# A change to a kernel

A Trainium2 kernel in raw Bass. Each change is traced through the code before it is run; then its result is given, and at the end why.

## The inputs

From the reference program:

~~~python
kernel_name = 'mk_prb_d1_jaxref_r8_b3a478'
_drawn_inputs = setup_inputs
def setup_inputs(seed: int=0):
    np.random.seed(seed)
    _w = jnp.asarray
    def _L0_attn_setup():
        import jax, jax.numpy as jnp
        import numpy as np
        B, N, D_MODEL, H, D_HEAD = (1, 256, 128, 16, 64)
        A0, A1, LIM = (1.0, 1.0, 1.0)
        def _fastmax_causal_p1(q, k, v):
            qn = jnp.max(jnp.linalg.norm(q, axis=-1), axis=-1)[..., None, None]
            kn = jnp.max(jnp.linalg.norm(k, axis=-1), axis=-1)[..., None, None]
            q = LIM * q / qn
            k = LIM * k / kn
            n = q.shape[2]
            kv = jnp.cumsum(k[..., :, None] * v[..., None, :], axis=2)
            num = A0 * jnp.cumsum(v, axis=2) + A1 * jnp.einsum('bhnd,bhnde->bhne', q, kv)
            ksum = jnp.cumsum(k, axis=2)
            den = A0 * jnp.arange(1, n + 1, dtype=q.dtype) + A1 * jnp.einsum('bhnd,bhnd->bhn', q, ksum)
            return num / den[..., None]
        key = jax.random.key(seed)
        ks = jax.random.split(key, 6)
        s = 1.0 / np.sqrt(D_MODEL).astype(np.float32)
        return {'X': jax.random.normal(ks[0], (B, N, D_MODEL), jnp.float32), 'Wq': jax.random.normal(ks[1], (H * D_HEAD, D_MODEL), jnp.float32) * s, 'Wk': jax.random.normal(ks[2], (H * D_HEAD, D_MODEL), jnp.float32) * s, 'Wv': jax.random.normal(ks[3], (H * D_HEAD, D_MODEL), jnp.float32) * s, 'Wo': jax.random.normal(ks[4], (D_MODEL, H * D_HEAD), jnp.float32) * s, 'bo': jnp.zeros((D_MODEL,), jnp.float32)}
    _L0_attn_in = _L0_attn_setup()
    def _L0_ffn_setup():
        import jax, jax.numpy as jnp
        import numpy as np
        NUM_EXPERTS = 8
        TOP_K = 2
        B, T, D, F = (4, 256, 128, 352)
        key = jax.random.key(seed)
        ks = jax.random.split(key, 5)
        return {'x': jax.random.normal(ks[0], (B, T, D), dtype=jnp.float32), 'router_w': jax.random.normal(ks[1], (D, NUM_EXPERTS), dtype=jnp.float32) * 0.02, 'gate_proj': jax.random.normal(ks[2], (NUM_EXPERTS, D, F), dtype=jnp.float32) * 0.02, 'up_proj': jax.random.normal(ks[3], (NUM_EXPERTS, D, F), dtype=jnp.float32) * 0.02, 'down_proj': jax.random.normal(ks[4], (NUM_EXPERTS, F, D), dtype=jnp.float32) * 0.02}
    _L0_ffn_in = _L0_ffn_setup()
    _d = {'L0_attn_X': _L0_attn_in['X'], 'L0_attn_Wq': _L0_attn_in['Wq'], 'L0_attn_Wk': _L0_attn_in['Wk'], 'L0_attn_Wv': _L0_attn_in['Wv'], 'L0_attn_Wo': _L0_attn_in['Wo'], 'L0_attn_bo': _L0_attn_in['bo'], 'L0_ffn_router_w': _L0_ffn_in['router_w'], 'L0_ffn_gate_proj': _L0_ffn_in['gate_proj'], 'L0_ffn_up_proj': _L0_ffn_in['up_proj'], 'L0_ffn_down_proj': _L0_ffn_in['down_proj']}
    _x0 = _d['L0_attn_X']
    _d['L0_attn_X'] = jax.random.normal(jax.random.fold_in(jax.random.key(seed), 1), (8, 1024, 128), dtype=_x0.dtype)
    del _x0
    return _d
def setup_inputs(seed=0):
    import zlib
    import numpy as np
    out = dict(_drawn_inputs(seed))
    spreads = {'L0_attn_bo': (0.0, 0.42)}
    factors = {'L0_ffn_router_w': 8.0,
     'L0_ffn_gate_proj': 8.0,
     'L0_ffn_up_proj': 8.0,
     'L0_ffn_down_proj': 8.0,
     'L0_attn_Wq': 8.0,
     'L0_attn_Wk': 8.0}
    for name, (base, spread) in spreads.items():
        noise = np.random.default_rng([zlib.crc32(name.encode()), seed]).standard_normal(out[name].shape)
        drawn = base * np.exp(spread * noise) if base else spread * noise
        out[name] = jnp.asarray(drawn.astype(out[name].dtype))
    for name, factor in factors.items():
        out[name] = (out[name] * factor).astype(out[name].dtype)
    return out
~~~

## The kernel

This version passes the check below. Parts that the changes do not touch are left out, as marked.

~~~python
import concourse.bass as bass
from concourse import mybir
from contextlib import ExitStack
B, N, D = 8, 1024, 128
H, DH = 16, 64
E, F = 8, 352
P = 128
C = B * N // P
CB = N // P
Q, HQ = 4, H // 4
U = 8
VE = D + 1
K2 = 2
TILES = K2 * C + E
SLOTS = (TILES + 2) * P
ROW = D + 4
# ... lines 17 to 22 stand in the diff
def build(nc, x, wq, wk, wv, wo, bo, rw, gate, up, down, out):
    f32, f32r, bf16 = mybir.dt.float32, mybir.dt.float32r, mybir.dt.bfloat16
    i32, u32 = mybir.dt.int32, mybir.dt.uint32
    ALU, ACT, AX = mybir.AluOpType, mybir.ActivationFunctionType, mybir.AxisListType
    xs_d = nc.dram_tensor("sorted_tokens", (SLOTS, ROW), f32, kind="Internal").ap()
    ys_d = nc.dram_tensor("expert_rows", (K2 * B * N + SPARE * P, D), f32, kind="Internal").ap()
    ctx = ExitStack()
    with ctx:
        at = [nc.sbuf_base]
        def place(name, shape, dt=f32, size=4):
            n = size
            for d in shape[1:]:
                n *= d
            t = nc.alloc_sbuf_tensor_at(name, shape, dt, offset=at[0])
            at[0] += -(-n // 32) * 32
            return t
        at[0] = -(-at[0] // 32) * 32
        xa = place("xa", [P, C + 3, D])
# ... lines 41 to 47 left out
        xTh, xTl = place("xTh", [P, 2, 2 * P], f32r), place("xTl", [P, 2, 2 * P], f32r)
        ident = place("ident", [P, P])
# ... lines 50 to 56 stand in the diff
        Mt = place("Mt", [P, 2, D])
        Wx = place("Wx", [P, H, VE])
        cc = place("cc", [P, B + 1, H])
        slot = place("slot", [P, C, K2], i32)
        meta = place("meta", [P, C, K2, 2])
# ... lines 62 to 64 left out
        sidx = place("sidx", [P, 2, K2], i32)
        pay = place("pay", [P, 2, K2, ROW])
# ... lines 67 to 72 stand in the diff
        sq = place("sq", [P, 4, 512])
        ssq = place("ssq", [P, C, 2 * H])
        mx = place("mx", [P, B, 2 * H])
        mxa = place("mxa", [P, B, 2 * H])
        ra, rb = place("ra", [P, B, 2 * H]), place("rb", [P, B, 2 * H])
# ... lines 78 to 80 left out
        oh = place("oh", [P, K2, C, E])
        ohb = place("ohb", [P, K2, C, E], bf16, 2)
        pre = place("pre", [P, K2 * C, E])
        posn = place("posn", [P, K2 * C, E])
        slf = place("slf", [P, K2 * C])
        m1, m2, mm = place("m1", [P, C]), place("m2", [P, C]), place("mm", [P, C])
        wtop = place("wtop", [P, K2, C])
# ... lines 88 to 92 left out
        ge = place("ge", [P, TILES, E])
        tef = place("tef", [P, TILES])
# ... lines 95 to 101 stand in the diff
        xh, xl = place("xh", [P, 4, D], f32r), place("xl", [P, 4, D], f32r)
        zf = place("zf", [P, 2, HQ, P])
        Gf = place("Gf", [P, D])
        Gh, Gl = place("Gh", [P, 2, D], f32r), place("Gl", [P, 2, D], f32r)
        rden = place("rden", [P, Q, 2, 2])
        acc = place("acc", [P, 2, HQ, D])
# ... lines 108 to 116 stand in the diff
        wdi = place("wdi", [P, RT], i32)
        sl = place("sl", [P, 2, F])
        act_ = place("act_", [P, 2, FT * P])
        aT = place("aT", [P, 2, FT, P])
# ... lines 121 to 129 stand in the diff
        sems = {}
        def sem(name):
            sems[name] = ctx.enter_context(nc.semaphore(name))
            return sems[name]
        phase = sem("phase")
        s_pass = sem("s_pass")
        x_in, w_in, bo_in = [sem(f"x_in{n}") for n in range(8)], [sem(f"w_in{n}") for n in range(5)], sem("bo_in")
        s_ctr = sem("s_ctr")
        s_const, s_pool = sem("s_const"), sem("s_pool")
        s_tr, s_trh, s_trl = sem("s_tr"), sem("s_trh"), sem("s_trl")
        s_late, s_lateh, s_bs = sem("s_late"), sem("s_lateh"), sem("s_bs")
        s_stat, s_chain, s_rt, s_sqrt = sem("s_stat"), sem("s_chain"), sem("s_rt"), sem("s_sqrt")
        n_xn, n_xT, n_xTh, n_xTl = sem("n_xn"), sem("n_xT"), sem("n_xTh"), sem("n_xTl")
        n_qk, n_sq, n_red, n_lg, n_lc = sem("n_qk"), sem("n_sq"), sem("n_red"), sem("n_lg"), sem("n_lc")
        s_mx, s_all = sem("s_mx"), sem("s_all")
        r_oh, r_cnt = sem("r_oh"), sem("r_cnt")
        z_tail, z_out, c_xn, c_idx = sem("z_tail"), sem("z_out"), sem("c_xn"), sem("c_idx")
        c_out = [sem("c_out0"), sem("c_out1")]
        a_u, a_s, a_z, a_Y, a_G, a_xT = (sem(f"a_{n}") for n in ("u", "s", "z", "Y", "G", "xT"))
# ... lines 149 to 163 stand in the diff
        def start_ahead(eng, *pairs, spare=0):
            for s, n in pairs:
                eng.sem_inc(s, n * AHEAD - spare)
        def barrier(eng, n):
            eng.drain().then_inc(phase, 1)
            eng.wait_ge(phase, 5 * n)
# ... lines 170 to 175 left out
        FREED = {"u": (e_ul, U), "s": (e_Am, 4), "z": (e_z, 4), "G": (e_G, 1), "x": (e_xTl, 1)}
        def wide(kind, r, k=0):
            return bank[JOBS.index((kind, r, k)) % 4]
        def wait_wide(eng, p, kind, r, k=0):
            j = JOBS.index((kind, r, k)) - 4
# ... lines 181 to 185 left out
        LATE = [("M", n) for n in range(4)] + [("o", n) for n in range(2)] + [("W", n) for n in range(4)]
# ... lines 187 to 191 left out
        def _(sp):
            for n, (t, src) in enumerate(((wqn, wq), (wkn, wk))):
                sp.dma_start(t[:], src.rearrange("(t p) d -> p t d", p=P)).then_inc(w_in[n], 16)
            for n in range(8):
                sp.dma_start(xa[:, 1 + n * CB:1 + (n + 1) * CB, :],
                             x[n].rearrange("(c p) d -> p c d", p=P)).then_inc(x_in[n], 16)
            sp.dma_start(wvn[:], wv.rearrange("(t p) d -> p t d", p=P)).then_inc(w_in[2], 16)
# ... lines 199 to 204 stand in the diff
            sp.wait_ge(z_tail, 16)
# ... lines 206 to 219 stand in the diff
            with sp.Fori(0, TILES // RT) as i4:
                for r in range(RT):
                    i = i4 * RT + r
                    sp.wait_ge(f_xT, ev(1, i - 3))
# ... lines 224 to 238 stand in the diff
            start_ahead(pool, (e_y, 1), spare=1)
            for t in o_out:
                pool.sem_inc(t, 16)
# ... lines 242 to 244 left out
            pool.memset(onesf[:], 1.0).then_inc(s_pool, 1)
            pool.memset(before[:], 1.0).then_inc(s_pool, 1)
            pool.memset(ones[:], 1.0).then_inc(s_pool, 1)
            pool.memset(cc[:, B, :], 1.0).then_inc(s_pool, 1)
# ... lines 249 to 254 stand in the diff
            pool.affine_select(out=causal[:], in_=causal[:], compare_op=ALU.is_ge, fill=0.0,
                               base=0, pattern=[[1, P]], channel_multiplier=-1).then_inc(s_const, 1)
# ... lines 257 to 264 left out
            pool.iota(blank[:, :, DST], pattern=[[P, SPARE]], base=K2 * B * N, channel_multiplier=1,
                      allow_small_or_imprecise_dtypes=True).then_inc(s_const, 1)
            pool.iota(dump[:], pattern=[[0, 1]], base=K2 * B * N, channel_multiplier=1).then_inc(s_const, 1)
            pool.iota(meta[:, :, :, 0], pattern=[[P, C], [B * N, K2]], base=0, channel_multiplier=1,
                      allow_small_or_imprecise_dtypes=True).then_inc(s_const, 1)
            pool.wait_ge(s_const, 9)
            for n in range(2):
                for r in range(RT):
                    pool.indirect_dma_start(ys_d, bass.IndirectOffsetOnAxis(ap=dump[:], axis=0),
                                            blank[:, 0, 0:D], None).then_inc(f_sc[r], 16)
                    pool.wait_ge(f_sc[r], 16 * (n + 1))
# ... lines 276 to 282 stand in the diff
                                   cc[:, bass.ds(b, 1), hs].rearrange("p a h -> p (a h)").unsqueeze(2).broadcast_to([P, 2, D]),
                                   ALU.mult).then_inc(s_Mt, 1)
# ... lines 285 to 293 stand in the diff
                pool.sem_inc(s_pass, 1)
                pool.tensor_copy(sidx[:, s, :], slot[:, bass.ds(c, 1), :].rearrange("p a k -> p (a k)")).then_inc(c_idx, 1)
                pool.tensor_copy(pay[:, s, :, D:D + 2], meta[:, bass.ds(c, 1)].rearrange("p a k m -> p (a k) m")).then_inc(c_idx, 1)
                pool.wait_ge(c_idx, 2 * c + 2)
                pool.sem_inc(s_pass, 1)
                for k in range(K2):
                    pool.indirect_dma_start(
                        xs_d, bass.IndirectOffsetOnAxis(ap=sidx[:, s, k:k + 1], axis=0),
                        pay[:, s, k, :], None).then_inc(c_out[s], 16)
            def scores_lo(c, q):
                pool.wait_ge(e_Ah, ev(4, c, q))
                pool.tensor_tensor(Al[:, q], Am[:, q % 2], Ah[:, q], ALU.subtract).then_inc(e_Al, 1)
            def x_lo(c, r):
                pool.wait_ge(e_xh, ev(1, c))
                pool.tensor_tensor(xl[:, r % 4], xn[:, r % 4], xh[:, r % 4], ALU.subtract).then_inc(e_xl, 1)
            def y_add(c, s):
                pool.wait_ge(e_y, ev(1, c - 1))
                pool.wait_ge(e_Y, ev(4, c, 3))
                pool.tensor_tensor(ysum[:], acc[:, s, 0:2], acc[:, s, 2:4], ALU.add).then_inc(e_sum, 1)
                pool.wait_ge(e_sum, AHEAD + c + 2)
                pool.tensor_tensor(xa[:, bass.ds(c + 1, 1), :].rearrange("p a d -> p (a d)"),
                                   ysum[:, 0], ysum[:, 1], ALU.add).then_inc(e_y, 1)
            def attend_pair(p, pr, b, bp, half):
                A = 2 * p
                scores_lo(A, 0)
                scale_M(b + 1, 1 - bp, 4 * half + 2 * pr)
# ... lines 320 to 324 left out
                x_lo(A + 2, 2 * pr + 2)
                scores_lo(A + 1, 0)
                x_lo(A + 3, 2 * pr + 3)
                scores_lo(A + 1, 1)
                scatter(A + 1, 1)
                scores_lo(A + 1, 2)
# ... lines 331 to 343 stand in the diff
                    b = b2 * 2 + bp
                    with pool.Fori(0, CB // 4) as half:
                        for pr in range(2):
                            attend_pair(b * (CB // 2) + half * 2 + pr, pr, b, bp, half)
            y_add(C - 1, 1)
# ... lines 349 to 355 stand in the diff
                    pool.wait_ge(f_sc[r], 16 * (i4 + 2))
                    pool.wait_ge(f_wd, ev(1, i))
                    pool.sem_inc(s_pass, 1)
# ... lines 359 to 361 left out
                    pool.sem_inc(s_pass, 1)
                    pool.indirect_dma_start(ys_d, bass.IndirectOffsetOnAxis(ap=wdi[:, r:r + 1], axis=0),
                                            yt[:, r, :], None).then_inc(f_sc[r], 16)
# ... lines 365 to 375 stand in the diff
                        (e_xn, 1), (e_xh, 1), (e_xTh, 1), (f_xTh, 1), (f_sl, 1))
            start_ahead(act, (e_z, 4), (f_yt, 1), spare=2)
            place_of = {"q": 0, "k": 1024}
            for j, (kind, n) in enumerate(SETUP):
                act.wait_ge(s_tr, j + 1)
                o = place_of[kind] + 512 * n
                act.activation(WNh[:, o:o + 512], bank[j][:], ACT.Copy).then_inc(s_trh, 1)
            act.wait_ge(s_stat, 1)
            act.activation(t64[:, 1, :], t64[:, 0, :], ACT.Sqrt).then_inc(s_sqrt, 1)
            act.wait_ge(s_stat, 2)
            act.wait_ge(s_pool, 13)
            def normalised(dst, c, shift):
                return act.activation(dst, xa[:, bass.ds(c + 1, 1), :].rearrange("p a d -> p (a d)"), ACT.Identity,
                                      scale=rstd[:, bass.ds(c + 1, 1)], bias=shift[:, bass.ds(c + 1, 1)])
# ... lines 390 to 392 left out
            def xT_norms(c, s):
                act.wait_ge(n_xT, ev(1, c))
                act.wait_ge(n_lg, ev(1, c - 2))
                act.activation(xTh[:, s, 0:P], bank[4 + s][:, 0:P], ACT.Copy)
                act.activation(xTf[:, s, :], bank[4 + s][:, 0:P], ACT.Copy).then_inc(n_xTh, 1)
            xn_norms(0, 0)
            xT_norms(0, 0)
            with act.Fori(0, C // 2) as c2:
                for s in range(2):
                    c = c2 * 2 + s
                    xn_norms(c + 1, 1 - s)
                    for j in range(4):
# ... lines 405 to 421 stand in the diff
            def for_scatter(c, s, p):
                act.wait_ge(c_out[s], 16 * K2 * p)
# ... lines 424 to 429 left out
            def x_hi(c, r):
                act.wait_ge(e_xn, ev(1, c))
                act.wait_ge(a_z, ev(4, c - 4, 3))
                act.activation(xh[:, r % 4], xn[:, r % 4], ACT.Copy).then_inc(e_xh, 1)
            def transposed(c, r):
                act.wait_ge(a_xT, ev(1, c))
                act.activation(xTh[:, r // 2 % 2, P * (r % 2):P * (r % 2) + P], wide("x", 2 + r % 2)[:, 0:P],
                               ACT.Copy).then_inc(e_xTh, 1)
            def u_hi(p, g):
                act.wait_ge(a_u, ev(U, p, g))
# ... lines 440 to 442 left out
            def scores_hi(c, q):
                act.wait_ge(e_Am, ev(4, c, q))
                act.wait_ge(a_z, ev(4, c - 1, q))
                act.activation(Ah[:, q], Am[:, q % 2], ACT.Copy).then_inc(e_Ah, 1)
            def z_out_(c, r, q):
                act.wait_ge(a_z, ev(4, c, q))
                act.wait_ge(a_Y, ev(4, c, q - 2) if q >= 2 else ev(4, c - 1, q + 2))
                act.activation(zf[:, q % 2], wide("z", r, q)[:].rearrange("p (h i) -> p h i", i=P), ACT.Copy).then_inc(e_z, 1)
# ... lines 451 to 492 left out
            with act.Fori(0, C // 4) as c4:
                for pr in range(2):
                    attend_pair(c4 * 2 + pr, pr)
# ... lines 496 to 504 stand in the diff
                act.activation(xtTh[:, s, :], bank[0][:, 0:P], ACT.Copy).then_inc(f_xTh, 1)
            def result(i, r, s, uses):
                act.wait_ge(f_y, ev(1, i))
                act.wait_ge(f_sc[r], 16 * uses)
                act.activation(yt[:, r, :], bank[6 + s][:, 0:D], ACT.Copy, scale=wd[:, r, 1:2]).then_inc(f_yt, 1)
            act.preload_act_table(ACT.Silu)
            tile_hi(0, 0)
            with act.Fori(0, TILES // RT) as i4:
                for r in range(RT):
# ... lines 514 to 517 left out
                    act.activation(sl[:, s, :], bank[1 + s][:, 0:F], ACT.Silu).then_inc(f_sl, 1)
                    result(i - 2, (r - 2) % RT, s, i4 + 2 if r >= 2 else i4 + 1)
# ... lines 520 to 528 stand in the diff
        def _(dve):
            start_ahead(dve, (n_xTl, 1), (n_red, 4), (n_lc, 1), (e_ul, U), (e_Am, 4), (e_G, 1), (e_Gs, 1),
                        (e_xTl, 1), (f_xTl, 1), (f_wd, 1), (f_act, 1), (o_b, 1))
            start_ahead(dve, (e_r, 4), (e_Y, 4), spare=3)
            start_ahead(dve, (f_aTc, 1), spare=1)
            links = [0]
            def link(ins):
                links[0] += 1
                ins.then_inc(s_chain, 1)
                dve.wait_ge(s_chain, links[0])
            def rsqrt(dst, val, root, tmp):
                link(dve.reciprocal(dst, root))
                link(dve.tensor_tensor(tmp, dst, dst, ALU.mult))
                link(dve.tensor_tensor(tmp, tmp, val, ALU.mult))
                link(dve.tensor_scalar(tmp, tmp, -0.5, 1.5, ALU.mult, ALU.add))
                link(dve.tensor_tensor(dst, dst, tmp, ALU.mult))
            def centre(n, t):
                dve.wait_ge(w_in[n], 16)
                link(dve.tensor_reduce(wmean[:, n, :], t[:], AX.X, ALU.add))
                link(dve.tensor_scalar(wmean[:, n, :], wmean[:, n, :], 1.0 / D, None, ALU.mult))
                dve.tensor_tensor(t[:], t[:], wmean[:, n, :].unsqueeze(2).broadcast_to([P, 8, D]),
                                  ALU.subtract).then_inc(s_ctr, 1)
            centre(0, wqn)
            centre(1, wkn)
            for n in range(B + 1):
                if n < B:
                    dve.wait_ge(x_in[n], 16)
                    for c in range(n * CB, n * CB + CB):
                        dve.bn_stats(eqw[:, c, 0:6], xa[:, c + 1, :]).then_inc(s_bs, 1)
                if n > 0:
                    dve.wait_ge(s_bs, n * CB)
                    for c in range((n - 1) * CB, n * CB):
                        links[0] += 1
                        dve.bn_aggr(mv[:, c, :], eqw[:, c, 0:6]).then_inc(s_chain, 1)
            dve.wait_ge(s_chain, links[0])
            dve.tensor_scalar(t64[:, 0, :], mv[:, :, 1], EPS, None, ALU.add).then_inc(s_stat, 1)
            place_of = {"q": 0, "k": 1024}
            for j, (kind, n) in enumerate(SETUP):
# ... lines 567 to 578 stand in the diff
            xTl_norms(0, 0)
            with dve.Fori(0, C // 2) as c2:
                for s in range(2):
                    c = c2 * 2 + s
                    for j in range(4):
                        dve.wait_ge(n_sq, ev(4, c, j))
# ... lines 585 to 591 stand in the diff
            dve.wait_ge(n_red, ev(4, C - 1, 3))
            dve.wait_ge(n_lc, ev(1, C - 1))
            dve.tensor_reduce(mx[:], ssq[:].rearrange("p (b c) h -> p b h c", b=B), AX.X, ALU.max).then_inc(s_mx, 1)
            bc = [P, C, E]
            link(dve.tensor_reduce(m1[:], L[:], AX.X, ALU.max))
            def first_of(best, src, k):
                link(dve.tensor_tensor(eqw[:], src[:], best[:].unsqueeze(2).broadcast_to(bc), ALU.is_equal))
                link(dve.tensor_tensor(eqw[:], eqw[:], ord8[:].unsqueeze(1).broadcast_to(bc), ALU.mult))
                link(dve.tensor_reduce(slf[:, 0:C], eqw[:], AX.X, ALU.max))
                link(dve.tensor_tensor(oh[:, k], ord8[:].unsqueeze(1).broadcast_to(bc),
                                       slf[:, 0:C].unsqueeze(2).broadcast_to(bc), ALU.is_equal))
# ... lines 603 to 608 stand in the diff
            link(dve.tensor_reduce(m2[:], L2[:], AX.X, ALU.max))
            first_of(m2, L2, 1)
            dve.tensor_tensor(mm[:], m2[:], m1[:], ALU.subtract).then_inc(s_rt, 1)
            dve.wait_ge(s_sqrt, 3)
            link(dve.tensor_scalar(m1[:], mm[:], 1.0, None, ALU.add))
# ... lines 614 to 628 stand in the diff
            link(dve.tensor_single_scalar(cnti[:], cnti[:], 7, ALU.logical_shift_right))
            link(dve.tensor_copy(til[:], cnti[:]))
            link(dve.tensor_tensor_scan(endt[:], onesf[:, 0:E], til[:], 0.0, ALU.mult, ALU.add))
            link(dve.tensor_tensor(base[:], endt[:], til[:], ALU.subtract))
# ... lines 633 to 638 stand in the diff
                link(dve.tensor_tensor(posn[:, kc], posn[:, kc], bank[k][:].rearrange("p (c e) -> p c e", e=E), ALU.add))
            link(dve.tensor_tensor(posn[:], posn[:], base[:].unsqueeze(1).broadcast_to([P, K2 * C, E]), ALU.add))
            link(dve.tensor_tensor(posn[:], posn[:], oh[:].rearrange("p k c e -> p (k c) e"), ALU.mult))
            link(dve.tensor_reduce(slf[:], posn[:], AX.X, ALU.add))
            link(dve.tensor_copy(slot[:].rearrange("p c k -> p k c"), slf[:].rearrange("p (k c) -> p k c", k=K2)))
            link(dve.tensor_tensor(ge[:], iot[:].unsqueeze(2).broadcast_to([P, TILES, E]),
                                   endt[:].unsqueeze(1).broadcast_to([P, TILES, E]), ALU.is_ge))
            link(dve.tensor_reduce(tef[:], ge[:], AX.X, ALU.add))
            link(dve.tensor_scalar(tef[:], tef[:], float(E - 1), None, ALU.min))
# ... lines 648 to 661 stand in the diff
                dve.tensor_tensor(xTl[:, r // 2 % 2, t], wide("x", 2 + r % 2)[:, 0:P],
                                  xTh[:, r // 2 % 2, t], ALU.subtract).then_inc(e_xTl, 1)
            def u_lo(p, g):
                dve.wait_ge(e_uh, ev(U, p, g))
                dve.scalar_tensor_tensor(ul[:, g].rearrange("p h i -> p (h i)"), wide("u", 0, g)[:], 1.0 / D,
                                         uh[:, g].rearrange("p h i -> p (h i)"), ALU.add, ALU.subtract).then_inc(e_ul, 1)
            def mask(c, s, q):
                dve.wait_ge(a_s, ev(4, c, q))
                dve.wait_ge(e_Al, ev(4, c, q - 2) if q >= 2 else ev(4, c - 1, q + 2))
                dve.tensor_tensor(Am[:, q % 2], wide("s", s, q)[:].rearrange("p (h i) -> p h i", i=P),
                                  causal[:].unsqueeze(1).broadcast_to([P, HQ, P]), ALU.mult).then_inc(e_Am, 1)
            def ys(q):
                return ybank[q % 2][:, :, 0:2 * VE].rearrange("p b (h e) -> p b h e", e=VE)
# ... lines 675 to 677 left out
            def weigh(c, s, q):
# ... lines 679 to 681 left out
                else:
# ... lines 683 to 692 stand in the diff
                dve.wait_ge(a_G, ev(1, c))
                dve.tensor_tensor(Gf[:], wide("G", s)[:, 0:D], Gf[:], ALU.add).then_inc(e_G, 1)
            def G_split(c, s):
                dve.wait_ge(e_G, ev(1, c))
                dve.wait_ge(a_z, ev(4, c - 1, 3))
                dve.tensor_copy(Gh[:, 1 - s], Gf[:]).then_inc(s_gh, 1)
                dve.wait_ge(s_gh, c + 1)
# ... lines 700 to 705 stand in the diff
                        p = b * (CB // 2) + half * 2 + pr
# ... lines 707 to 745 left out
                dve.wait_ge(e_Gs, ev(1, b * CB + CB))
                for t in (Gf[:], Gh[:, 0].bitcast(f32), Gl[:, 0].bitcast(f32)):
                    last = dve.memset(t, 0.0)
                last.then_inc(s_new, 1)
                dve.wait_ge(s_new, b + 2)
# ... lines 751 to 753 left out
            barrier(dve, 2)
            dve.memset(act_[:], 0.0).then_inc(f_ms, 1)
            dve.memset(wd[:], 0.0).then_inc(f_ms, 1)
# ... lines 757 to 763 stand in the diff
            def tile_meta(i, r):
# ... lines 765 to 767 left out
            def hidden_out(i, s):
                dve.wait_ge(f_aT, ev(1, i))
                dve.wait_ge(f_y, ev(1, i - 2))
                dve.tensor_copy(aT[:, s].rearrange("p t i -> p (t i)"), bank[5][:, 0:FT * P]).then_inc(f_aTc, 1)
# ... lines 772 to 774 left out
            with dve.Fori(0, TILES // RT) as i4:
                for r in range(RT):
# ... lines 777 to 782 left out
                    dve.wait_ge(f_aT, ev(1, i - 2))
# ... lines 784 to 798 stand in the diff
                        (a_xT, 1), (f_xT, 1), (f_g, 1), (f_u, 1))
# ... lines 800 to 809 left out
            def transpose4(dst, kind, n):
                for i in range(4):
                    last = pe.transpose(dst[:, P * i:P * i + P], natural[kind][:, 4 * n + i, :], ident[:])
                return last
            for j, (kind, n) in enumerate(SETUP):
                transpose4(bank[j], kind, n).then_inc(s_tr, 1)
# ... lines 816 to 823 left out
            with pe.Fori(0, C // 2) as c2:
                for s in range(2):
                    c = c2 * 2 + s
                    pe.wait_ge(n_xTl, ev(1, c))
                    for j in range(4):
# ... lines 829 to 835 stand in the diff
            pe.wait_ge(n_sq, ev(4, C - 1, 3))
            pe.wait_ge(w_in[3], 16)
            pe.wait_ge(s_ctr, 3)
            for j, (kind, n) in enumerate(LATE):
# ... lines 840 to 842 left out
                if kind == "o":
                    last = transpose4(dst, "o", n)
                else:
                    if kind == "W":
                        pe.wait_ge(s_lateh, 6)
                    left, right = (wqn, wkn) if kind == "M" else (wvn, WoT)
# ... lines 849 to 853 left out
            pe.wait_ge(s_lateh, len(LATE))
            pe.wait_ge(r_oh, 2)
            pe.wait_ge(n_sq, ev(4, C - 1, 3))
            for k in range(K2):
# ... lines 858 to 860 left out
            barrier(pe, 1)
# ... lines 862 to 866 left out
            def u(p, pr, b, bp, g):
                wait_wide(pe, p, "u", 0, g)
# ... lines 869 to 875 stand in the diff
                pe.wait_ge(e_ul, ev(U, p, 2 * q + 1))
                t = slice(P * s, P * s + P)
                split3(wide("s", s, q)[:].rearrange("p (h i) -> p h i", i=P), xTh[:, pr, t], xTl[:, pr, t],
                       uh[:, 2 * q:2 * q + 2, :, t].rearrange("p g h i -> p (g h) i"),
                       ul[:, 2 * q:2 * q + 2, :, t].rearrange("p g h i -> p (g h) i")).then_inc(a_s, 1)
            def z(p, r, x_slot, q, b=None, last=False):
# ... lines 882 to 886 left out
                if r >= 0:
                    pe.wait_ge(e_xl, ev(1, c))
                    pe.wait_ge(e_Gs, ev(1, c))
                if b is not None:
                    pe.wait_ge(s_new, b + 1)
# ... lines 892 to 897 left out
                split3(dst, xh[:, x_slot], xl[:, x_slot], Ah[:, q], Al[:, q], start=False).then_inc(a_z, 1)
# ... lines 899 to 951 left out
            pe.wait_ge(s_dummy, 12)
# ... lines 953 to 963 left out
            barrier(pe, 2)
            pe.wait_ge(f_ms, 3)
            pe.wait_ge(f_wl, E)
            pe.wait_ge(f_dn, 32 * E)
# ... lines 968 to 972 left out
            def gate_up(i, s, ex, g, free, done):
# ... lines 974 to 976 left out
                split3(bank[1 + 2 * g + s][:, 0:F], xtTh[:, s, :], xtTl[:, s, :], wh, wl).then_inc(done, 1)
# ... lines 978 to 1009 left out
            barrier(pe, 3)
# ... lines 1011 to 1027 left out
~~~

## The check

Each version is built for the chip and then run in the instruction-level simulator with its race detector on. The run must end, and the outputs must be finite and agree with the reference within bounds. A version can fail by a data race, a semaphore race, a deadlock, NaN or inf, wrong values, a read of memory that it has not written, or a refusal by the build. The simulator fills memory that was never written with NaN and refuses most reads of bytes that still belong to an earlier tile. The race detector takes semaphore waits and drains, with what follows from them, as order. Queue order serves between TensorE's matmuls and transposes, except in the row-tile case below; on another engine it does not order a compute instruction's write after an earlier compute instruction's read, whatever the distance. It also counts as data races, when nothing orders them, two engines on one PSUM bank and 32-partition quadrant, reads included; two matmuls from different row tiles of one tiling mode into one bank and quadrant; and two Pool instructions in which different Q7 cores both read or both write the same 16 partitions, the cores being counted from each operand's start partition. A wait on an engine's compute instruction covers its earlier compute instructions. Most reads of SBUF or PSUM bytes last written under another tensor's name are refused, padding included.

## Change 1, to the kernel above

~~~diff
--- before.py
+++ after.py
@@ -17,6 +17,7 @@
 DST, WGT = D, D + 1
 SPARE = 2 * E + 1
 RT = 8
+OB = 4
 FT = 3
 AHEAD = 8
 EPS = 1e-5
@@ -50,7 +51,6 @@
         causal = place("causal", [P, P])
         before = place("before", [P, P], bf16, 2)
         ones = place("ones", [P, P], bf16, 2)
-        onesf = place("onesf", [P, P])
         blank = place("blank", [P, SPARE, ROW])
         bob = place("bob", [P, D])
         Mf = place("Mf", [P, H, D])
@@ -67,6 +67,7 @@
         shared = at[0]
         WNh, WNl = place("WNh", [P, 2 * H * DH], f32r), place("WNl", [P, 2 * H * DH], f32r)
         rwf = place("rwf", [P, E])
+        onesf = place("onesf", [P, P])
         WoT = place("WoT", [P, 8, D])
         xTf = place("xTf", [P, 2, P])
         wqn, wkn, wvn, won = (place(n, [P, 8, D]) for n in ("wqn", "wkn", "wvn", "won"))
@@ -95,7 +96,7 @@
         padf = place("padf", [P, E])
         end1 = at[0]
         at[0] = shared
-        Mh, Ml = place("Mh", [P, 2, H, D], f32r), place("Ml", [P, 2, H, D], f32r)
+        Mh, Ml = zip(*((place(f"Mh{n}", [P, H, D], f32r), place(f"Ml{n}", [P, H, D], f32r)) for n in range(2)))
         uh, ul = place("uh", [P, U, 2, 2 * P], f32r), place("ul", [P, U, 2, 2 * P], f32r)
         Am = place("Am", [P, 2, HQ, P])
         Ah, Al = place("Ah", [P, Q, HQ, P], f32r), place("Al", [P, Q, HQ, P], f32r)
@@ -108,9 +109,7 @@
         ysum = place("ysum", [P, 2, D])
         end2 = at[0]
         at[0] = shared
-        guf = place("guf", [P, 2, 2, F])
         guh, gul = place("guh", [P, E, 2, F], f32r), place("gul", [P, E, 2, F], f32r)
-        dn = place("dn", [P, E, FT, D])
         xt = place("xt", [P, RT, ROW])
         xtTh, xtTl = place("xtTh", [P, 2, P], f32r), place("xtTl", [P, 2, P], f32r)
         wd = place("wd", [P, RT, 2])
@@ -121,9 +120,14 @@
         yt = place("yt", [P, RT, D])
         end3 = at[0]
         at[0] = shared
-        er = place("er", [P, 2, K2, CB, D])
-        ot = place("ot", [P, 2, CB, D])
-        assert max(end1, end2, end3, at[0]) <= nc.sbuf_usable_end, (end1, end2, end3, at[0])
+        er = place("er", [P, OB, K2, CB, D])
+        ot = place("ot", [P, OB, CB, D])
+        end4 = at[0]
+        top = nc.sbuf_usable_end // 32 * 32 - 4 * E * (2 * F + FT * D)
+        at[0] = top
+        gu = place("gu", [P, E, 2, F])
+        dn = place("dn", [P, E, FT, D])
+        assert max(end1, end2, end3, end4) <= top and at[0] <= nc.sbuf_usable_end, (end1, end2, end3, end4, top)
         bank = [ctx.enter_context(nc.psum_tensor(f"bank{n}", [P, 512], f32)) for n in range(4)]
         ybank = [ctx.enter_context(nc.psum_tensor(f"ybank{n}", [P, 2, 512], f32)) for n in range(2)]
         bank += [ybank[n][:, m] for n in range(2) for m in range(2)]
@@ -149,15 +153,16 @@
         e_uh, e_ul, e_Am, e_Ah, e_Al, e_z, e_r, e_Y, e_sum, e_y, e_G, e_Gs, e_xn, e_xh, e_xl, e_xTh, e_xTl, e_M = (
             sem(f"e_{n}") for n in ("uh", "ul", "Am", "Ah", "Al", "z", "r", "Y", "sum", "y", "G", "Gs",
                                     "xn", "xh", "xl", "xTh", "xTl", "M"))
+        s_cc, s_pad = sem("s_cc"), sem("s_pad")
         s_Mt, s_Mh, s_gh, s_new, s_dummy = sem("s_Mt"), sem("s_Mh"), sem("s_gh"), sem("s_new"), sem("s_dummy")
-        f_w, f_wh, f_wl = [sem("f_w0"), sem("f_w1")], sem("f_wh"), sem("f_wl")
+        f_w, f_wh, f_wl = sem("f_w"), sem("f_wh"), sem("f_wl")
         f_dn, f_dz = sem("f_dn"), sem("f_dz")
         f_xt, f_sc = [sem(f"f_xt{n}") for n in range(RT)], [sem(f"f_sc{n}") for n in range(RT)]
         f_xT, f_xTh, f_xTl, f_wd, f_wi, f_g, f_u, f_sl, f_act, f_aT, f_aTc, f_y, f_yt = (
             sem(f"f_{n}") for n in
             ("xT", "xTh", "xTl", "wd", "wi", "g", "u", "sl", "act", "aT", "aTc", "y", "yt"))
-        o_in, o_out = [sem("o_in0"), sem("o_in1")], [sem("o_out0"), sem("o_out1")]
-        o_a, o_b, o_h = sem("o_a"), sem("o_b"), sem("o_h")
+        o_in, o_out = [sem(f"o_in{n}") for n in range(OB)], [sem(f"o_out{n}") for n in range(OB)]
+        o_a, o_b = sem("o_a"), sem("o_b")
         f_ms = sem("f_ms")
         def ev(n, c, k=0):
             return n * (c + AHEAD) + k + 1
@@ -199,6 +204,12 @@
             sp.dma_start(won[:], wo.rearrange("o (t d) -> o t d", d=D)).then_inc(w_in[3], 16)
             sp.dma_start(rwf[:], rw).then_inc(w_in[4], 16)
             sp.dma_start(bob[:], bo.rearrange("(a d) -> a d", a=1).broadcast_to([P, D])).then_inc(bo_in, 16)
+            sp.dma_start(gu[:, :, 0, :], gate.rearrange("e d f -> d e f")).then_inc(f_w, 16)
+            sp.dma_start(gu[:, :, 1, :], up.rearrange("e d f -> d e f")).then_inc(f_w, 16)
+            sp.wait_ge(f_dz, 1)
+            for e in range(E):
+                sp.dma_start(dn[:, e, 0:2, :], down[e, 0:256, :].rearrange("(t p) d -> p t d", p=P)).then_inc(f_dn, 16)
+                sp.dma_start(dn[0:F - 256, e, 2, :], down[e, 256:F, :]).then_inc(f_dn, 16)
             sp.wait_ge(s_const, 7)
             sp.dma_start(xs_d[(K2 * C + 1) * P:SLOTS, :].rearrange("(t p) d -> p t d", p=P),
                          blank[:, E:SPARE, :]).then_inc(z_tail, 16)
@@ -206,14 +217,6 @@
             sp.wait_ge(bo_in, 16)
             barrier(sp, 1)
             barrier(sp, 2)
-            sp.wait_ge(f_dz, 1)
-            for e in range(E):
-                if e >= 2:
-                    sp.wait_ge(f_wl, e - 1)
-                sp.dma_start(guf[:, e % 2, 0, :], gate[e]).then_inc(f_w[e % 2], 16)
-                sp.dma_start(guf[:, e % 2, 1, :], up[e]).then_inc(f_w[e % 2], 16)
-                sp.dma_start(dn[:, e, 0:2, :], down[e, 0:256, :].rearrange("(t p) d -> p t d", p=P)).then_inc(f_dn, 16)
-                sp.dma_start(dn[0:F - 256, e, 2, :], down[e, 256:F, :]).then_inc(f_dn, 16)
             def load_tile(i, r):
                 sp.dma_start(xt[:, r, :], xs_d[bass.ds((i + 1) * P, P), :]).then_inc(f_xt[r], 16)
             load_tile(0, 0)
@@ -224,15 +227,15 @@
                     sp.wait_ge(f_wd, ev(1, i - 3))
                     load_tile(i + 1, (r + 1) % RT)
             barrier(sp, 3)
-            with sp.Fori(0, B // 2) as b2:
-                for s in range(2):
-                    b = b2 * 2 + s
-                    sp.wait_ge(o_b, ev(1, b - 2))
+            with sp.Fori(0, B // OB) as b4:
+                for s in range(OB):
+                    b = b4 * OB + s
+                    sp.wait_ge(o_b, ev(1, b - OB))
                     for k in range(K2):
                         sp.dma_start(er[:, s, k], ys_d[bass.ds((b + B * k) * N, N), :].rearrange("(c p) d -> p c d", p=P)
                                      ).then_inc(o_in[s], 16)
-            for s in range(2):
-                sp.wait_ge(o_out[s], 16 * (B // 2 + 1))
+            for s in range(OB):
+                sp.wait_ge(o_out[s], 16 * (B // OB + 1))
         @block.gpsimd
         def _(pool):
             start_ahead(pool, (e_M, U), (e_Al, 4), (e_xl, 1), (e_sum, 1), (o_a, 1), (f_wi, 1))
@@ -249,6 +252,7 @@
             for t in (xa[:, 0, :], xa[:, C + 1:C + 3, :], rstd[:, C + 1:C + 3], nmr[:, C + 1:C + 3], nmr1[:, C + 1:C + 3],
                       pay[:, :, :, D + 2:ROW]):
                 pool.memset(t, 0.0).then_inc(s_pool, 1)
+            pool.memset(dn[:, :, FT - 1, :], 0.0).then_inc(f_dz, 1)
             pool.wait_ge(s_pool, 13)
             pool.affine_select(out=ident[:], in_=ident[:], compare_op=ALU.not_equal, fill=1.0,
                                base=0, pattern=[[-1, P]], channel_multiplier=1).then_inc(s_const, 1)
@@ -276,7 +280,6 @@
             pool.wait_ge(s_mx, 1)
             pool.partition_all_reduce(mxa[:].rearrange("p b h -> p (b h)"), mx[:].rearrange("p b h -> p (b h)"),
                                       P, bass.bass_isa.ReduceOp.max).then_inc(s_all, 1)
-            barrier(pool, 1)
             def scale_M(b, bp, g):
                 hs = bass.ds(2 * g, 2)
                 pool.tensor_tensor(Mt[:], Mf[:, hs, :],
@@ -285,9 +288,9 @@
                 pool.wait_ge(s_Mt, U * b + g + 1)
                 pool.wait_ge(a_u, ev(U, 4 * b - 5, g))
                 pool.sem_inc(s_pass, 1)
-                pool.tensor_copy(Mh[:, bp, hs, :], Mt[:]).then_inc(s_Mh, 1)
+                pool.tensor_copy(Mh[bp][:, hs, :], Mt[:]).then_inc(s_Mh, 1)
                 pool.wait_ge(s_Mh, U * b + g + 1)
-                pool.tensor_tensor(Ml[:, bp, hs, :], Mt[:], Mh[:, bp, hs, :], ALU.subtract).then_inc(e_M, 1)
+                pool.tensor_tensor(Ml[bp][:, hs, :], Mt[:], Mh[bp][:, hs, :], ALU.subtract).then_inc(e_M, 1)
                 pool.wait_ge(e_M, ev(U, b, g))
             def scatter(c, s):
                 pool.wait_ge(c_xn, c + 1)
@@ -331,13 +334,18 @@
                 scale_M(b + 1, 1 - bp, 4 * half + 2 * pr + 1)
                 scores_lo(A + 1, 3)
                 y_add(A, 0)
-            x_lo(0, 0)
-            x_lo(1, 1)
-            for g in range(U):
+            pool.wait_ge(s_cc, 1)
+            for g in range(U - 2):
                 scale_M(0, 0, g)
+            pool.wait_ge(s_pad, 1)
             for e in range(E):
                 pool.indirect_dma_start(xs_d, bass.IndirectOffsetOnAxis(ap=pad[:, e:e + 1], axis=0),
                                         blank[:, e, :], None).then_inc(z_out, 16)
+            barrier(pool, 1)
+            x_lo(0, 0)
+            x_lo(1, 1)
+            for g in range(U - 2, U):
+                scale_M(0, 0, g)
             pool.wait_ge(z_out, 16 * E)
             with pool.Fori(0, B // 2) as b2:
                 for bp in range(2):
@@ -349,7 +357,6 @@
             for s in range(2):
                 pool.wait_ge(c_out[s], 16 * K2 * (C // 2))
             barrier(pool, 2)
-            pool.memset(dn[64:P, :, FT - 1, :], 0.0).then_inc(f_dz, 1)
             with pool.Fori(0, TILES // RT) as i4:
                 for r in range(RT):
                     i = i4 * RT + r
@@ -365,11 +372,10 @@
             for r in range(RT):
                 pool.wait_ge(f_sc[r], 16 * (TILES // RT + 2))
             barrier(pool, 3)
-            with pool.Fori(0, B // 2) as b2:
-                for s in range(2):
-                    b = b2 * 2 + s
-                    pool.wait_ge(o_in[s], 16 * K2 * (b2 + 1))
-                    pool.tensor_tensor(er[:, s, 0], er[:, s, 0], bob[:].unsqueeze(1).broadcast_to([P, CB, D]), ALU.add).then_inc(o_a, 1)
+            with pool.Fori(0, B // OB) as b4:
+                for s in range(OB):
+                    pool.wait_ge(o_in[s], 16 * K2 * (b4 + 1))
+                    pool.tensor_tensor(er[:, s, 0], er[:, s, 0], er[:, s, 1], ALU.add).then_inc(o_a, 1)
         @block.scalar
         def _(act):
             start_ahead(act, (n_xn, 1), (n_xTh, 1), (n_sq, 4), (e_uh, U), (e_Ah, 4),
@@ -405,17 +411,22 @@
                         act.wait_ge(n_qk, ev(4, c, j))
                         act.wait_ge(n_red, ev(4, c - 1, j))
                         act.activation(sq[:, j, :], bank[j][:], ACT.Square).then_inc(n_sq, 1)
-                        if j == 1:
+                        if j == 0:
                             xT_norms(c + 1, 1 - s)
-            for j, (kind, n) in enumerate(LATE):
+            def late_out(j):
+                kind, n = LATE[j]
                 act.wait_ge(s_late, j + 1)
                 if kind == "o":
                     dst = WoT[:, 4 * n:4 * n + 4, :]
                 else:
                     dst = Mf[:, heads_of(n), :] if kind == "M" else Wx[:, heads_of(n), 0:D]
                 act.activation(dst, bank[j % 4][:].rearrange("p (h d) -> p h d", d=D), ACT.Copy).then_inc(s_lateh, 1)
+            for j in range(6):
+                late_out(j)
             act.wait_ge(s_all, 1)
             act.activation(ra[:], mxa[:], ACT.Sqrt).then_inc(s_sqrt, 1)
+            for j in range(6, len(LATE)):
+                late_out(j)
             act.wait_ge(s_rt, 1)
             act.activation(mm[:], mm[:], ACT.Exp).then_inc(s_sqrt, 1)
             barrier(act, 1)
@@ -496,9 +507,9 @@
             z_out_(C - 1, -1, 2)
             z_out_(C - 1, -1, 3)
             barrier(act, 2)
+            act.wait_ge(f_w, 32)
             for e in range(E):
-                act.wait_ge(f_w[e % 2], 32 * (e // 2 + 1))
-                act.activation(guh[:, e], guf[:, e % 2], ACT.Copy).then_inc(f_wh, 1)
+                act.activation(guh[:, e], gu[:, e], ACT.Copy).then_inc(f_wh, 1)
             def tile_hi(i, s):
                 act.wait_ge(f_xT, ev(1, i))
                 act.wait_ge(f_u, ev(1, i - 2))
@@ -520,9 +531,9 @@
             result(TILES - 2, RT - 2, 0, TILES // RT + 1)
             result(TILES - 1, RT - 1, 1, TILES // RT + 1)
             barrier(act, 3)
-            with act.Fori(0, B // 2) as b2:
-                for s in range(2):
-                    b = b2 * 2 + s
+            with act.Fori(0, B // OB) as b4:
+                for s in range(OB):
+                    b = b4 * OB + s
                     act.wait_ge(o_b, ev(1, b))
                     act.dma_start(out[bass.ds(b * CB, CB)].rearrange("c p d -> p c d"), ot[:, s]).then_inc(o_out[s], 16)
         @block.vector
@@ -567,12 +578,12 @@
                 o = place_of[kind] + 512 * n
                 dve.wait_ge(s_trh, j + 1)
                 dve.tensor_tensor(WNl[:, o:o + 512], bank[j][:], WNh[:, o:o + 512], ALU.subtract).then_inc(s_trl, 1)
-            centre(2, wvn)
             dve.wait_ge(s_sqrt, 1)
             rsqrt(rstd[:, 1:C + 1], t64[:, 0, :], t64[:, 1, :], mm[:])
             dve.scalar_tensor_tensor(nmr[:, 1:C + 1], mv[:, :, 0], -1.0, rstd[:, 1:C + 1], ALU.mult, ALU.mult).then_inc(s_stat, 1)
             dve.wait_ge(s_stat, 2)
             dve.tensor_scalar(nmr1[:, 1:C + 1], nmr[:, 1:C + 1], 1.0, None, ALU.add).then_inc(s_stat, 1)
+            centre(2, wvn)
             def xTl_norms(c, s):
                 dve.wait_ge(n_xTh, ev(1, c))
                 dve.tensor_tensor(xTl[:, s, 0:P], bank[4 + s][:, 0:P], xTh[:, s, 0:P], ALU.subtract).then_inc(n_xTl, 1)
@@ -585,7 +596,7 @@
                         dve.tensor_reduce(ssq[:, bass.ds(c, 1), 8 * j:8 * j + 8].rearrange("p a h -> p (a h)"),
                                           sq[:, j, :].rearrange("p (h e) -> p h e", e=DH),
                                           AX.X, ALU.add).then_inc(n_red, 1)
-                        if j == 1:
+                        if j == 0:
                             xTl_norms(c + 1, 1 - s)
                     dve.wait_ge(n_lg, ev(1, c))
                     dve.tensor_copy(L[:, bass.ds(c, 1), :].rearrange("p a e -> p (a e)"), bank[6 + s][:, 0:E]).then_inc(n_lc, 1)
@@ -603,6 +614,10 @@
                 dve.tensor_copy(ohb[:, k], oh[:, k]).then_inc(r_oh, 1)
             dve.wait_ge(s_const, 9)
             first_of(m1, L, 0)
+            dve.wait_ge(s_sqrt, 2)
+            rsqrt(rb[:], mxa[:], ra[:], mx[:])
+            link(dve.tensor_tensor(cc[:, 0:B, :], rb[:, :, 0:H], rb[:, :, H:2 * H], ALU.mult))
+            dve.sem_inc(s_cc, 1)
             link(dve.scalar_tensor_tensor(L2[:].rearrange("p c e -> p (c e)"),
                                           oh[:, 0].rearrange("p c e -> p (c e)"), -3.0e38,
                                           L[:].rearrange("p c e -> p (c e)"), ALU.mult, ALU.add))
@@ -614,15 +629,15 @@
             link(dve.reciprocal(wtop[:, 0, :], m1[:]))
             link(dve.tensor_tensor(wtop[:, 1, :], wtop[:, 0, :], mm[:], ALU.mult))
             link(dve.tensor_copy(meta[:, :, :, 1], wtop[:].rearrange("p k c -> p c k")))
-            rsqrt(rb[:], mxa[:], ra[:], mx[:])
-            link(dve.tensor_tensor(cc[:, 0:B, :], rb[:, :, 0:H], rb[:, :, H:2 * H], ALU.mult))
             dve.wait_ge(r_cnt, 1)
             for k in range(K2):
                 for e in range(E):
                     first = 0.0 if k == 0 else pre[:, C - 1, e:e + 1]
-                    link(dve.tensor_tensor_scan(pre[:, k * C:(k + 1) * C, e], onesf[:, 0:C],
+                    links[0] += 1
+                    dve.tensor_tensor_scan(pre[:, k * C:(k + 1) * C, e], onesf[:, 0:C],
                                                 bank[2 + k][:].rearrange("p (c e) -> p c e", e=E)[:, :, e],
-                                                first, ALU.mult, ALU.add))
+                                                first, ALU.mult, ALU.add).then_inc(s_chain, 1)
+                dve.wait_ge(s_chain, links[0])
             link(dve.tensor_copy(cnt[:], pre[:, K2 * C - 1, :]))
             link(dve.tensor_scalar(til[:], cnt[:], float(P - 1), None, ALU.add))
             link(dve.tensor_copy(cnti[:], til[:]))
@@ -633,6 +648,7 @@
             link(dve.tensor_scalar(base[:], base[:], float(P), float(P), ALU.mult, ALU.add))
             link(dve.tensor_scalar(padf[:], endt[:], float(P), iop[:, 0:1], ALU.mult, ALU.add))
             link(dve.tensor_copy(pad[:], padf[:]))
+            dve.sem_inc(s_pad, 1)
             for k in range(K2):
                 kc = slice(k * C, (k + 1) * C)
                 link(dve.tensor_tensor(posn[:, kc], pre[:, kc], bank[2 + k][:].rearrange("p (c e) -> p c e", e=E), ALU.subtract))
@@ -648,14 +664,6 @@
             link(dve.memset(tile_e[:, 0:2], 0))
             link(dve.tensor_copy(tile_e[:, 2:TILES + 2], tef[:]))
             barrier(dve, 1)
-            for t, v in ((Gf[:], 0.0), (Gh[:].bitcast(f32), 0.0), (Gl[:].bitcast(f32), 0.0), (Wx[:, :, D:VE], 1.0 / D),
-                         (xh[:, 3].bitcast(f32), 1.0), (xl[:, 3].bitcast(f32), 0.0),
-                         (Ah[:, 2:4].bitcast(f32), 1.0), (Al[:, 2:4].bitcast(f32), 0.0),
-                         (uh[:, 4:8].bitcast(f32), 0.0), (ul[:, 4:8].bitcast(f32), 0.0), (zf[:, 1], 1.0), (acc[:, 1], 0.0)):
-                dve.memset(t, v).then_inc(s_dummy, 1)
-            dve.wait_ge(s_dummy, 12)
-            dve.sem_inc(e_Gs, 1)
-            dve.sem_inc(s_new, 1)
             def transposed_lo(c, r):
                 t = slice(P * (r % 2), P * (r % 2) + P)
                 dve.wait_ge(e_xTh, ev(1, c))
@@ -683,10 +691,12 @@
                     dve.wait_ge(e_Y, ev(4, c, q - 1))
                 for i in range(HQ):
                     y_, d_ = ys(q)[:, i // 2, i % 2, 0:D], rden[:, q, i // 2, i % 2:i % 2 + 1]
-                    if q == 0 and i > 0:
+                    if q == 0 and i > 1:
                         last = dve.tensor_scalar(acc[:, s, i], y_, d_, None, ALU.mult)
                     else:
-                        before_ = xa[:, bass.ds(c + 1, 1), :].rearrange("p a d -> p (a d)") if q == 0 else acc[:, s, i]
+                        before_ = acc[:, s, i]
+                        if q == 0:
+                            before_ = bob[:] if i == 1 else xa[:, bass.ds(c + 1, 1), :].rearrange("p a d -> p (a d)")
                         last = dve.scalar_tensor_tensor(acc[:, s, i], y_, d_, before_, ALU.mult, ALU.add)
                 last.then_inc(e_Y, 1)
             def G_add(c, s):
@@ -700,6 +710,14 @@
                 dve.tensor_tensor(Gl[:, 1 - s], Gf[:], Gh[:, 1 - s], ALU.subtract).then_inc(e_Gs, 1)
             transposed_lo(0, 0)
             transposed_lo(1, 1)
+            for t, v in ((Gf[:], 0.0), (Gh[:].bitcast(f32), 0.0), (Gl[:].bitcast(f32), 0.0), (Wx[:, :, D:VE], 1.0 / D),
+                         (xh[:, 3].bitcast(f32), 1.0), (xl[:, 3].bitcast(f32), 0.0),
+                         (Ah[:, 2:4].bitcast(f32), 1.0), (Al[:, 2:4].bitcast(f32), 0.0),
+                         (uh[:, 4:8, :, P:2 * P].bitcast(f32), 0.0), (ul[:, 4:8, :, P:2 * P].bitcast(f32), 0.0), (zf[:, 1], 1.0), (acc[:, 1], 0.0)):
+                dve.memset(t, v).then_inc(s_dummy, 1)
+            dve.wait_ge(s_dummy, 12)
+            dve.sem_inc(e_Gs, 1)
+            dve.sem_inc(s_new, 1)
             with dve.Fori(0, B) as b:
                 with dve.Fori(0, CB // 4) as half:
                     for pr in range(2):
@@ -757,7 +775,7 @@
             dve.memset(aT[:], 0.0).then_inc(f_ms, 1)
             for e in range(E):
                 dve.wait_ge(f_wh, e + 1)
-                dve.tensor_tensor(gul[:, e], guf[:, e % 2], guh[:, e], ALU.subtract).then_inc(f_wl, 1)
+                dve.tensor_tensor(gul[:, e], gu[:, e], guh[:, e], ALU.subtract).then_inc(f_wl, 1)
             def tile_lo(i, s):
                 dve.wait_ge(f_xTh, ev(1, i))
                 dve.tensor_tensor(xtTl[:, s, :], bank[0][:, 0:P], xtTh[:, s, :], ALU.subtract).then_inc(f_xTl, 1)
@@ -784,15 +802,12 @@
                     dve.tensor_tensor(act_[:, s, 0:F], bank[3 + s][:, 0:F], sl[:, s, :], ALU.mult).then_inc(f_act, 1)
             hidden_out(TILES - 1, 1)
             barrier(dve, 3)
-            with dve.Fori(0, B // 2) as b2:
-                for s in range(2):
-                    b = b2 * 2 + s
-                    dve.wait_ge(o_in[s], 16 * K2 * (b2 + 1))
-                    dve.wait_ge(o_out[s], 16 * (b2 + 1))
-                    dve.tensor_tensor(ot[:, s], er[:, s, 1], xa[:, bass.ds(b * CB + 1, CB), :], ALU.add).then_inc(o_h, 1)
-                    dve.wait_ge(o_h, b + 1)
+            with dve.Fori(0, B // OB) as b4:
+                for s in range(OB):
+                    b = b4 * OB + s
+                    dve.wait_ge(o_out[s], 16 * (b4 + 1))
                     dve.wait_ge(o_a, ev(1, b))
-                    dve.tensor_tensor(ot[:, s], ot[:, s], er[:, s, 0], ALU.add).then_inc(o_b, 1)
+                    dve.tensor_tensor(ot[:, s], er[:, s, 0], xa[:, bass.ds(b * CB + 1, CB), :], ALU.add).then_inc(o_b, 1)
         @block.tensor
         def _(pe):
             start_ahead(pe, (n_xT, 1), (n_qk, 4), (n_lg, 1), (a_u, U), (a_s, 4), (a_G, 1),
@@ -829,7 +844,7 @@
                         pe.wait_ge(n_sq, ev(4, c - 1, j))
                         w = slice(512 * j, 512 * j + 512)
                         split3(bank[j][:], xTh[:, s, 0:P], xTl[:, s, 0:P], WNh[:, w], WNl[:, w]).then_inc(n_qk, 1)
-                        if j == 1:
+                        if j == 0:
                             xT_for_norms(c + 1, 1 - s)
                     pe.wait_ge(n_lc, ev(1, c - 2))
                     pe.matmul(bank[6 + s][:, 0:E], xTf[:, s, :], rwf[:], start=True, stop=True).then_inc(n_lg, 1)
@@ -869,7 +884,7 @@
                 pe.wait_ge(e_M, ev(U, b, g))
                 for n in range(2):
                     last = split3(wide("u", 0, g)[:, 2 * P * n:2 * P * n + 2 * P],
-                                  Mh[:, bp, 2 * g + n, :], Ml[:, bp, 2 * g + n, :], xTh[:, pr, :], xTl[:, pr, :])
+                                  Mh[bp][:, 2 * g + n, :], Ml[bp][:, 2 * g + n, :], xTh[:, pr, :], xTl[:, pr, :])
                 last.then_inc(a_u, 1)
             def scores(p, pr, s, q):
                 wait_wide(pe, p, "s", s, q)
~~~

### Trace

1. The diff, in order.
 - `OB = 4` is added.
 - `onesf` moves into the shared area.
 - `Mh`/`Ml` become two pairs of tensors.
 - `guf` goes. `gu` and `dn` are placed at `top`, near the SBUF end, with a new assertion.
 - `er`/`ot` grow to `OB` slots.
 - Semaphores `s_cc`, `s_pad` are new. `f_w` is now single, `o_in`/`o_out` have 4 each, and `o_h` goes.
 - SP loads `gu`, `dn` before barrier 1. The final phase runs by fours.
 - Pool: `dn` memset is early, and `scale_M` for g 0..5 and the `pad` scatters run before barrier 1.
 - ACT: the late copies are split around the `ra` Sqrt.
 - DVE: `cc` is computed earlier, the count scans are batched, the seeding memsets move, and `bob` enters through `acc[:, s, 1]`.
 - PE: `j == 0` replaces `j == 1`, and `Mh[bp]` indexing is used.

2. Early scaling. Does `Mh[0]` destroy weights that are still read? `WNh` is 2048 * 4 = 8192 bytes at `shared`, and `WNl` is the next 8192. `Mh0`, `Ml0` are 16 * 128 * 4 = 8192 each at the same two places. Pool waits `s_cc` 1. DVE increments it after `s_sqrt` 2, which follows `s_all`, `s_mx`, and DVE's wait on `n_red` ev(4, 63, 3). The norm matmuls are finished by then. `Mf` is also ready: ACT's Sqrt comes after `late_out` 0..5, which contains all four M copies. `scale_M(0,0,0)` waits `a_u` for 8 * 3 + 1 = 25 while PE starts it at 64. The early scaling is ordered.

3. ACT's split. Can `s_all` wait on something behind it? `s_all` needs `s_mx`, which DVE raises from the norm results, after its waits on `n_red` and `n_lc`. The `W` matmuls need `s_lateh` 6, which the first six copies give. `s_sqrt` counts 1, 2, 3 in ACT order, and DVE waits 2 and later 3. No cycle appears in the printed lines.

4. Pad scatters. `pad` rows are `endt * 128 + iop`. With 16384 assignments in 8 experts, the last `endt` exceeds 128 unless every count is a multiple of 128. SP's `z_tail` DMA writes `xs_d` rows from 129 * 128 to 138 * 128, so the last expert's pad tile lies in that range. Is `z_tail` complete before the scatter? The printed wait on it is SP's, `sp.wait_ge(z_tail, 16)`, followed by `barrier(sp, 1)`. The scatters were behind that barrier and now follow only `s_pad`, a DVE increment. No printed wait orders the two DRAM writes. The Trainium skill, on DMA, states that issuing on queues gives no order and only the completion semaphore does. This is a race candidate if the kernel runs.

5. Weights. `dn[:, :, 2, :]` is zeroed by Pool with `f_dz`, SP waits `f_dz` 1, then loads; PE waits `f_dn` 32 * 8 = 256, matching sixteen DMAs of 16. `gu` takes two DMAs, `f_w` 32, and ACT waits for 32. The producers and their names fit.

6. Final phase. For b = 0, `o_b` ev(1, -4) = 5, below the start of 8. For b = 4 SP waits 9, after the first output. `o_in[s]` reaches 32 then 64, and Pool waits 32, 64. Pool starts `o_out[s]` at 16, and DVE waits 16 then 32. SP ends at 48. Counts agree. `bob` now enters once per chunk through `acc[:, s, 1]`, so the removed addition is replaced.

7. Space. `gu` and `dn` are now live alongside every phase. Is `end2 <= top`? They take 4 * 8 * (704 + 384) = 34816 bytes. A lower bound for `end2` comes from printed placements only, starting at zero.
 - Before `shared`: `xa` 131 * 512 = 67072; `xTh`, `xTl` 4096; `ident`, `causal` 1024; `before`, `ones` 512; `blank` 17 * 132 * 4 = 8976, rounded to 8992; `bob` 512; `Mf` 8192; `Mt` 1024; `Wx` 16 * 129 * 4 = 8256; `cc` 576; `slot` 512; `meta` 1024; `sidx` 32; `pay` 2112. Sum 103936.
 - Phase 2: four `Mh`/`Ml` 32768; `uh`, `ul` 16384 each = 32768; `Am` 4096; `Ah`, `Al` 16384; `xh`, `xl` 4096; `zf` 4096; `Gf` 512; `Gh`, `Gl` 2048; `rden` 64; `acc` 4096; `ysum` 1024. Sum 101952.
 - So `end2` is at least 205888.

8. The limit. The Trainium skill's SBUF page gives 224 KiB per partition, about 208 KiB usable after the descriptor scratch. The old kernel fits that: its phase 2 has the same total, with `onesf`'s 512 bytes more before `shared`, giving at least 206400. The new `top` is about 212,800 - 34816, about 178,000. The bound 205888 exceeds it by about 27,900 bytes.

9. Could another reading of the limit save it? With all 229376 physical bytes usable, `top` would be 194560, still 11328 below the bound. Unprinted tensors only raise `end2`. Moving `onesf` out saves 512 bytes. Dropping `guf` and the old `dn` shrinks phase 3 only, so it does not lower phase 2. The line `assert max(end1, end2, end3, end4) <= top` is therefore false.

10. Ranking. The assertion is evaluated while the kernel is being built, before any instruction runs, and fails on every schedule. The `z_tail` against pad-scatter overlap would matter only in a simulation that is never reached. The forecast is a build that stops for lack of SBUF space.

Verdict before the run: the build refuses it (chance of passing: 3 in 100).

### Result

The version failed with a data race.

~~~text
RaceCondition: Single-core race (core 0)
WRITE(sorted_tokens) without proper synchronization with prior op WRITE(sorted_tokens) that updates z_tail to 16, but this WRITE only waited on z_tail >= 0. Both are SDMA packets (numbered per (queue, engine) ring, over the whole run, in the order their producers registered them): prior is packets on HWDGE queue of SP (qSPDynamicHW) engines 0,1,2,3,4,5,6,7,8,9,10,11,12,13,14,15 (#32 on engine 0); current is packet #23 on SWDGE queue 0 (qPoolDynamic) engine 0: different DMA queues, and nothing but a waited semaphore orders packets across queues. Remedy: wait the earlier DMA's semaphore before i [cut]
Prior Instruction I-185 :  SP DMACopy wait:S[s_const]>=7 out=[dt.float32@sorted_tokens_set+2179584:[[132, 128], [16896, 9], [1, 132]]] in=[dt.float32@blank_63_set+1056:[[2244, 128], [132, 9], [1, 132]]] queue=qSPDynamicHW mode=Copy oob_is_err=True cce_op=AluOpType.bypass single_packet=False ant_dge_precooked=True  update:S[z_tail]+=16
Current Instruction I-572 :  PL DMACopy out=[dt.float32@sorted_tokens_set:[[132, 17664], [1, 132]]] in=[dt.float32@blank_63_set+924:[[2244, 128], [1, 132]], dt.int32@pad_71_set+7:[[8, 128], [1, 1]], R[Pool_last_index_570]] queue=qPoolDynamic mode=Copy oob_is_err=True cce_op=AluOpType.bypass single_packet=False ant_dge_precooked=False  update:S[z_out]+=16
~~~

## Trying a fix

Step 4 found it: I-185, SP's tail write, raises `z_tail` to 16, while I-572, an expert-7 `pad` scatter on Pool's queue, waited only for `z_tail >= 0`. Pool must wait for 16 before the early scatters; their place before barrier 1 can stay.

~~~diff
--- before.py
+++ after.py
@@ -339,4 +339,5 @@
                 scale_M(0, 0, g)
             pool.wait_ge(s_pad, 1)
+            pool.wait_ge(z_tail, 16)
             for e in range(E):
                 pool.indirect_dma_start(xs_d, bass.IndirectOffsetOnAxis(ap=pad[:, e:e + 1], axis=0),
~~~

The full count of 16 means that the tail write has landed before any `pad` scatter starts. SP reaches that write after `f_dz` 1 and `s_const` 7, both raised by Pool earlier, so no cycle arises. The later token scatters still follow `z_out`. The main risk is a second fault after barrier 1: the seeding memsets now follow `transposed_lo`, and PE's lines around `s_dummy` are not printed. A pass is more likely than not. Chance of passing: 83 in 100.

The patched version passed the check.

The run confirms that one wait on `z_tail` before the `pad` scatters cures the race, and that no second fault showed, the feared one around the seeding memsets included; the patched version was not run on a chip. The early scaling and scatters stay before barrier 1. What is given up is the overlap of the `pad` scatters with the tail write. No other printed place needs the same repair.

## Why change 1 failed

Across the two DMA queues here only a waited completion semaphore orders these two writes of the same DRAM rows: the message says so, and the Trainium skill's DMA page agrees. In the kernel before the change, SP's `sp.wait_ge(z_tail, 16)` came before its `barrier(sp, 1)`, and the scatters came after `barrier(pool, 1)`. Of that order, `s_cc` and `s_pad` carry nothing: DVE raises both, and the message shows that no wait on `z_tail` stood behind them.

On a chip the order is equally undefined. Token scatters still follow barrier 1, so only blank rows compete. Their printed difference is `DST`, always a spare row that the last phase never reads. Harm looks unlikely, but the rest of `blank`'s fill is left out and the case was not run.

The trace in hindsight. Step 7 went wrong: "`xa` 131 * 512 = 67072". `C = B * N // P` is 8 * 1024 / 128 = 64, so `xa` has 67 rows of 512 bytes, 34304. The sum before `shared` becomes 71168, and the bound on `end2` 173120. That lies about 4,900 bytes below step 8's `top` of about 178,000, so the printed placements do not show an overflow; the build in fact went through.

Step 8's bound for the old kernel is 173632, not 206400, and its excess of about 27,900 does not exist. Step 9's excess of 11328 falls with it: 173120 is 21440 under 194560. Only the `xa` item took `C` as 128; the `slot` and `meta` items of the same sum, and step 4's row 129 * 128, use 64.

Step 4 had the real fault. Step 10 put it behind the false build refusal. The patched version keeps every placement of the failing one and passed, so the space assertion holds.

To carry over. When DMA writes are moved ahead of a barrier, list each other DMA that writes or reads the same rows, on any queue, and whose completion wait stood before that barrier; then check what still orders it with the moved writes. Two writes are not ordered by sharing a queue either. Compute derived constants such as `C` once, and use that one value in every item of a space sum.
